# A change to a kernel

A Trainium2 kernel in Tile for eight cores. Each change is traced through the code before it is run; then its result is given, and at the end why.

## The inputs

From the reference program:

~~~python
kernel_name = 'mk_decoder_preln_d1_seqx_r8_ae37d6'
~~~

The reference program's inputs, by name, type and shape, before any split over the cores:

~~~text
x: bfloat16 [32, 64, 512]
ctx_4096: bfloat16 [32, 64, 512]
L0_attn_qkv_w: bfloat16 [12288, 512]
L0_attn_out_w: bfloat16 [512, 4096]
L0_attn_gate_w: bfloat16 [4096, 512]
L0_attn_norm_w: bfloat16 [4096]
L0_xattn_Wq: bfloat16 [64, 64]
L0_xattn_bq: bfloat16 [64]
L0_xattn_Wk: bfloat16 [64, 64]
L0_xattn_bk: bfloat16 [64]
L0_xattn_Wv: bfloat16 [64, 64]
L0_xattn_bv: bfloat16 [64]
L0_ffn_identity: bfloat16 [512, 512]
~~~

## The kernel

This version passes the check below.

~~~python
from contextlib import ExitStack
import ml_dtypes
import numpy as np
import concourse.bass as bass
import concourse.tile as tile
from concourse import mybir
BF = mybir.dt.bfloat16
F32 = mybir.dt.float32
ALU = mybir.AluOpType
ACT = mybir.ActivationFunctionType
AX = mybir.AxisListType
GROUPS = [list(range(8))]
ALL = ("core_a", "core_b", "hbm")
NJ = 4
NH = 4
def input_shard_spec():
    return {
        "L0_attn_qkv_w": (ALL, None),
        "L0_attn_gate_w": (ALL, None),
        "L0_attn_out_w": (None, ALL),
        "L0_attn_norm_w": (ALL,),
    }
def _constants():
    heads, layer, n_layers = 32, 1, 32
    base = 1.0 / 2.0 ** (8.0 / heads)
    factor = 1.0 - layer / (n_layers - 1 + 1e-5) + 1e-5
    slope = base ** (np.arange(heads) + 1.0) * factor
    p = np.arange(128)
    same = (p[:, None] // 64) == (p[None, :] // 64)
    diff = p[None, :] - p[:, None]
    keep = same & (diff >= 0)
    mask = np.where(keep[None], np.exp(-slope[:, None, None] * np.maximum(diff, 0)[None]), 0.0)
    mask = mask.reshape(8, NH, 128, 128).transpose(0, 2, 1, 3).reshape(8, 128, NH * 128)
    ident = np.eye(128)
    sel = np.zeros((128, 4, 128))
    for t in range(4):
        for c in range(16):
            sel[c::16, t, 4 * c + t] = 1.0
    twice = np.zeros((128, 128))
    twice[:64] = np.concatenate([np.eye(64), np.eye(64)], axis=1)
    common = np.concatenate([ident, sel.reshape(128, 512), twice], axis=1)
    return mask.astype(ml_dtypes.bfloat16), common.astype(ml_dtypes.bfloat16)
def kernel(tc, ins, outs):
    nc = tc.nc
    mask_np, common_np = _constants()
    mask_d = nc.inline_tensor(mask_np, name="decay_mask")
    common_d = nc.inline_tensor(common_np, name="ident_sel")
    x, ctx = ins["x"], ins["ctx_4096"]
    qkvw, gw, ow = ins["L0_attn_qkv_w"], ins["L0_attn_gate_w"], ins["L0_attn_out_w"]
    with ExitStack() as es:
        P = es.enter_context(tc.sbuf_pool(name="const", bufs=1))
        W = es.enter_context(tc.sbuf_pool(name="work", bufs=3))
        S = es.enter_context(tc.sbuf_pool(name="small", bufs=4))
        PS = es.enter_context(tc.psum_pool(name="psum", bufs=2))
        es.enter_context(nc.allow_non_contiguous_dma(reason="small parameter vectors"))
        ET = mybir.EngineType
        es.enter_context(tc.manual_schedule(engines={ET.PE, ET.Activation, ET.DVE, ET.SP}))
        common = P.tile([128, 768], BF, name="common")
        ident = common[:, 0:128]
        sel = common[:, 128:640].rearrange("p (t c) -> p t c", t=4)
        twice = common[:, 640:768]
        ctxs = P.tile([128, 4, 512], BF, name="ctxs")
        wqk = P.tile([128, 3, 128], BF, name="wqk")
        bqk = P.tile([128, 3], BF, name="bqk")
        uf = P.tile([128, 1], F32, name="uf")
        bvf = P.tile([128, 1], F32, name="bvf")
        xs = [P.tile([128, 4, 512], BF, name=f"xs{j}") for j in range(NJ)]
        xT = [P.tile([128, 4, 4, 128], BF, name=f"xT{j}") for j in range(NJ)]
        wqkT = P.tile([128, 4, 4, 256], BF, name="wqkT")
        wvT = P.tile([128, 4, 512], BF, name="wvT")
        gT = P.tile([128, 4, 512], BF, name="gT")
        oT = P.tile([128, 4, 512], BF, name="oT")
        iT = P.tile([128, 4, 512], BF, name="iT")
        nw = P.tile([128, 4], BF, name="nw")
        nwf = P.tile([128, 4], F32, name="nwf")
        mask = P.tile([128, 4, 128], BF, name="mask")
        xres = P.tile([128, 3, 512], BF, name="xres")
        ones = P.tile([128, 128], BF, name="ones")
        avg = P.tile([128, 128], BF, name="avg")
        mhalf = P.tile([128, 4], F32, name="mhalf")
        amat = P.tile([128, 128], BF, name="amat")
        wvp = P.tile([128, 128], BF, name="wvp")
        wvD = P.tile([128, 128], BF, name="wvD")
        PT = [P.tile([128, 4, 4, 128], BF, name=f"PT{j}") for j in range(NJ)]
        recv01 = P.tile([128, 514], BF, name="recv01")
        recv2 = P.tile([128, 514], BF, name="recv2")
        recv3 = P.tile([128, 2056], BF, name="recv3")
        gath01 = P.tile([128, 8, 512], BF, name="gath01")
        gath2 = P.tile([64, 8, 512], BF, name="gath2")
        gath3 = [P.tile([64, 8, 256], BF, name=f"gath3{h}") for h in range(2)]
        res01 = P.tile([128, 512], BF, name="res01")
        res2 = P.tile([128, 512], BF, name="res2")
        res3 = [P.tile([128, 256], BF, name=f"res3{h}") for h in range(2)]
        part = {}
        scr = P.tile([128, 1], F32, name="scr")
        warm = P.tile([128, 512], BF, name="warm")
        xv = x.rearrange("(j t h) c f -> j (h c) t f", j=4, t=4, h=2)
        nc.sync.dma_start(out=xs[0][:, 0], in_=xv[0][:, 0])
        nc.scalar.dma_start(out=xs[0][:, 1], in_=xv[0][:, 1])
        nc.gpsimd.dma_start(out=common[:, 0:128], in_=common_d[:, 0:128])
        nc.scalar.dma_start(out=xs[0][:, 2:4], in_=xv[0][:, 2:4])
        nc.vector.memset(warm[:], 0.0)
        nc.vector.memset(wqk[:], 0.0)
        nc.vector.memset(bqk[:], 0.0)
        nc.vector.memset(mhalf[:], -0.5)
        nc.vector.memset(ones[:], 1.0)
        nc.vector.memset(avg[:], 1.0 / 512.0)
        nc.vector.memset(wvD[:], 0.0)
        nc.vector.memset(ctxs[64:128], 0.0)
        nc.scalar.activation(out=nwf[:, 0:1], in_=mhalf[:, 0:1], func=ACT.Silu)
        for i in range(NH):
            nc.sync.dma_start_transpose(out=wvT[:, :, i * 128:(i + 1) * 128],
                                        in_=qkvw[i * 384 + 256:i * 384 + 384, :])
        for i in range(NH):
            nc.sync.dma_start_transpose(out=wqkT[:, :, i, :], in_=qkvw[i * 384:i * 384 + 256, :])
        nc.gpsimd.dma_start(out=mask[:], in_=mask_d[bass.ds(nc.gpsimd.partition_id(), 1), :, :].rearrange("o p (i n) -> (o p) i n", i=4))
        pid = nc.sync.partition_id()
        nc.sync.dma_start(out=xs[1][:], in_=xv[1])
        nc.sync.dma_start(out=ctxs[0:64], in_=ctx.rearrange("(j r) c f -> r c j f", j=4)[bass.ds(pid, 1)].rearrange("o c j f -> (o c) j f"))
        for k, n in enumerate(("L0_xattn_Wq", "L0_xattn_Wk", "L0_xattn_Wv")):
            nc.sync.dma_start(out=wqk[0:64, k, 0:64], in_=ins[n][:, :])
        for k, n in ((0, "L0_xattn_bq"), (2, "L0_xattn_bv")):
            nc.sync.dma_start(out=bqk[0:64, k:k + 1], in_=ins[n].rearrange("(p o) -> p o", o=1))
        nc.sync.dma_start_transpose(out=gT[:], in_=gw[:, :])
        nc.sync.dma_start(out=common[:, 128:768], in_=common_d[:, 128:768])
        nc.sync.dma_start(out=xs[2][:], in_=xv[2])
        nc.sync.dma_start(out=nw[:], in_=ins["L0_attn_norm_w"].rearrange("(i p) -> p i", p=128))
        nc.sync.dma_start(out=xs[3][:], in_=xv[3])
        nc.sync.dma_start_transpose(out=oT[:], in_=ow[:, :])
        def late_loads():
            nc.sync.dma_start_transpose(out=iT[:], in_=ins["L0_ffn_identity"][:, :])
            xrv = x.rearrange("(j r) c f -> r c j f", j=4)[bass.ds(pid, 1)].rearrange("o c j f -> (o c) j f")
            nc.sync.dma_start(out=xres[64:128, 0, :], in_=xrv[:, 1])
            nc.sync.dma_start(out=xres[0:64, 0, :], in_=xrv[:, 0])
            nc.sync.dma_start(out=xres[0:64, 1:3, :], in_=xrv[:, 2:4])
            for k in range(1, 3):
                nc.sync.dma_start(out=xres[64:128, k, :], in_=warm[64:128, :])
            nc.sync.dma_start(out=recv2[64:128, 0:512], in_=warm[64:128, :])
            nc.vector.memset(recv2[64:128, 512:514], 0.0)
        def warm_up(n, tag="mm", bufs=4):
            ps = PS.tile([128, 512], F32, name="pw", tag=tag, bufs=bufs)
            for k in range(n):
                nc.tensor.matmul(ps[:], lhsT=warm[:, 0:128], rhs=warm[:], start=k == 0, stop=k == n - 1)
        def rstd_of(var_ap, n, p, eps, scale, tag):
            t = S.tile([p, n], F32, name=f"ve_{tag}", tag=f"ve_{tag}")
            nc.vector.tensor_scalar(out=t[:], in0=var_ap, scalar1=scale, scalar2=eps, op0=ALU.mult, op1=ALU.add)
            r = S.tile([p, n], F32, name=f"rs_{tag}", tag=f"rs_{tag}")
            nc.gpsimd.tensor_tensor(out=r[:], in0=t[:], in1=mhalf[0:p, 0:n], op=ALU.pow)
            return r
        lnr = {}
        lst = {}
        def ln_stat(j, t):
            if t == 0:
                lst[j] = S.tile([128, 4, 6], F32, name="st4", bufs=2)
            nc.vector.bn_stats(out=lst[j][:, t, :], in_=xs[j][:, t, :])
            if t == 3:
                mv = S.tile([128, 4, 2], F32, name="mv4")
                for u in range(4):
                    nc.vector.bn_aggr(out=mv[:, u, :], in_=lst[j][:, u, :])
                r = rstd_of(mv[:, :, 1], 4, 128, 1e-5, 1.0, "x4")
                for u in range(4):
                    lnr[j, u] = (mv[:, u, 0:1], r[:, u:u + 1])
        def ln_stats(j, t0, n):
            mv = S.tile([128, n, 2], F32, name="mv", tag=f"mv{n}")
            st = S.tile([128, n, 6], F32, name="st", tag=f"st{n}")
            for t in range(n):
                nc.vector.bn_stats(out=st[:, t, :], in_=xs[j][:, t0 + t, :])
            for t in range(n):
                nc.vector.bn_aggr(out=mv[:, t, :], in_=st[:, t, :])
            r = rstd_of(mv[:, :, 1], n, 128, 1e-5, 1.0, f"x{n}")
            for t in range(n):
                lnr[j, t0 + t] = (mv[:, t, 0:1], r[:, t:t + 1])
        def ln_apply(j, t, dst):
            m, r = lnr[j, t]
            (nc.gpsimd if j > 1 else nc.vector).tensor_scalar(out=dst, in0=xs[j][:, t, :], scalar1=m, scalar2=r, op0=ALU.subtract, op1=ALU.mult)
        def ln_head(t):
            xn = W.tile([128, 512], BF, name="xn", bufs=2)
            ln_apply(0, t, xn[:])
            ps = PS.tile([128, 4, 128], BF, name="pxT", tag="sa", bufs=2)
            for k in range(4):
                nc.tensor.transpose(ps[:, k, :], xn[:, k * 128:(k + 1) * 128], ident)
            nc.scalar.copy(out=xT[0][:, t], in_=ps[:])
        xn4 = {}
        def ln_rows(j, t):
            if t == 0:
                xn4[j] = W.tile([128, 4, 512], BF, name="xn4", bufs=2)
            ln_apply(j, t, xn4[j][:, t, :])
            if t == 3:
                nc.sync.dma_start_transpose(out=xT[j][:].rearrange("p t k n -> p (t k) n"),
                                            in_=xn4[j][:].rearrange("p t f -> p (t f)"))
        def xattn_setup():
            tp = PS.tile([128, 258], F32, name="tp", tag="p2", bufs=2)
            nc.tensor.matmul(tp[:, 0:128], lhsT=wqk[:, 0, :], rhs=wqk[:, 1, :], start=True, stop=True)
            nc.tensor.matmul(tp[:, 128:256], lhsT=wqk[:, 2, :], rhs=ident, start=True, stop=True)
            nc.tensor.matmul(tp[:, 256:257], lhsT=wqk[:, 1, :], rhs=bqk[:, 0:1], start=True, stop=True)
            nc.vector.tensor_copy(out=amat[:], in_=tp[:, 0:128])
            nc.vector.tensor_copy(out=wvp[:], in_=tp[:, 128:256])
            nc.vector.tensor_copy(out=uf[:], in_=tp[:, 256:257])
        def xattn_setup2():
            tp = PS.tile([128, 132], F32, name="tp2", tag="p2", bufs=2)
            nc.tensor.matmul(tp[:, 0:64], lhsT=twice, rhs=wvp[:, 0:64], start=True, stop=True)
            nc.tensor.matmul(tp[:, 64:65], lhsT=twice, rhs=bqk[:, 2:3], start=True, stop=True)
            for h in range(2):
                nc.vector.tensor_copy(out=wvD[h * 64:(h + 1) * 64, h * 64:(h + 1) * 64], in_=tp[h * 64:(h + 1) * 64, 0:64])
            nc.vector.tensor_copy(out=bvf[:], in_=tp[:, 64:65])
        qk, prob = {}, {}
        def xattn_qk(j):
            q = W.tile([128, 512], BF, name="xq", bufs=3)
            ps = PS.tile([128, 512], F32, name="pqk", tag="p2", bufs=2)
            nc.tensor.matmul(ps[:], lhsT=amat[:], rhs=ctxs[:, j, :], start=True, stop=True)
            nc.vector.tensor_scalar(out=q[:], in0=ps[:], scalar1=uf[:], scalar2=None, op0=ALU.add)
            qk[j] = q
        def xattn_r(j, t):
            q = qk[j]
            if t == 0:
                prob[j] = (W.tile([128, 4, 512], BF, name="prob", tag="prob", bufs=2),
                           S.tile([128, 4], F32, name="psums"), S.tile([128, 4], F32, name="nmax"))
            pr, sm, nm = prob[j]
            ps = PS.tile([128, 512], F32, name="pR", tag="p2", bufs=2)
            nc.tensor.matmul(ps[:], lhsT=q[:, t * 128:(t + 1) * 128], rhs=ctxs[:, j, :], start=True, stop=True)
            nc.vector.tensor_reduce(out=nm[:, t:t + 1], in_=ps[:], axis=AX.X, op=ALU.max, negate=True)
            nc.scalar.activation(out=pr[:, t, :], in_=ps[:], func=ACT.Exp, bias=nm[:, t:t + 1], accum_out=sm[:, t:t + 1])
        def xattn_scale(j):
            pr, sm, nm = prob[j]
            rc = S.tile([128, 4], F32, name="prec")
            nc.vector.reciprocal(out=rc[:], in_=sm[:])
            for t in range(4):
                nc.vector.tensor_scalar(out=pr[:, t, :], in0=pr[:, t, :], scalar1=rc[:, t:t + 1], scalar2=None, op0=ALU.mult)
            if j < 2:
                nc.sync.dma_start_transpose(out=PT[j][:].rearrange("p t k n -> p (t k) n"),
                                            in_=pr[:].rearrange("p t f -> p (t f)"))
        def prob_transpose(j, t):
            ps = PS.tile([128, 4, 128], BF, name="pPT", tag="p2", bufs=2)
            for k in range(4):
                nc.tensor.transpose(ps[:, k, :], prob[j][0][:, t, k * 128:(k + 1) * 128], ident)
            nc.vector.tensor_copy(out=PT[j][:, t], in_=ps[:])
        qT, kT, gS, vS, GT, SQ, ST = {}, {}, {}, {}, {}, {}, {}
        def proj(j, lhs, func, scale, tag):
            ps = PS.tile([128, 512], F32, name="pj", tag="mm", bufs=4)
            for kk in range(4):
                nc.tensor.matmul(ps[:], lhsT=lhs[:, kk, :], rhs=xT[j][:, :, kk, :], start=kk == 0, stop=kk == 3)
            o = W.tile([128, 512], BF, name=f"o{tag}", tag=f"o{tag}", bufs=4 if tag == "g" else 3)
            nc.scalar.activation(out=o[:], in_=ps[:], func=func, scale=scale)
            return o
        def unit_qk(j, i):
            qT[j, i] = proj(j, wqkT[:, :, i, 0:128], ACT.Silu, 1.0, "q")
            kT[j, i] = proj(j, wqkT[:, :, i, 128:256], ACT.Silu, 1.0, "k")
        def unit_g(j, i):
            gS[j, i] = proj(j, gT[:, :, i * 128:(i + 1) * 128], ACT.Tanh, 0.5, "g")
        psV = {}
        def v_half(j, t, h):
            if h == 0:
                psV[j, t] = PS.tile([128, 512], F32, name="pv", tag="mm", bufs=4)
            sl = slice(h * 256, (h + 1) * 256)
            for kk in range(4):
                nc.tensor.matmul(psV[j, t][:, sl], lhsT=xT[j][:, t, kk, :], rhs=wvT[:, kk, sl], start=kk == 0, stop=kk == 3)
            if h == 1:
                v_done(j, t)
        def unit_v(j, t):
            psV[j, t] = PS.tile([128, 512], F32, name="pv", tag="mm", bufs=4)
            for kk in range(4):
                nc.tensor.matmul(psV[j, t][:], lhsT=xT[j][:, t, kk, :], rhs=wvT[:, kk, :], start=kk == 0, stop=kk == 3)
            v_done(j, t)
        def v_done(j, t):
            ps = psV[j, t]
            o = W.tile([128, 512], BF, name="ov", bufs=7)
            nc.scalar.activation(out=o[:], in_=ps[:], func=ACT.Silu)
            vS[j, t] = o
        def unit_s(j, i):
            ps = PS.tile([128, 4, 128], F32, name="pS", tag="sa")
            for t in range(4):
                sl = slice(t * 128, (t + 1) * 128)
                nc.tensor.matmul(ps[:, t, :], lhsT=kT[j, i][:, sl], rhs=qT[j, i][:, sl], start=True, stop=True)
            o = W.tile([128, 4, 128], BF, name="oS", bufs=4)
            nc.vector.tensor_tensor(out=o[:], in0=ps[:], in1=mask[:, i:i + 1, :].to_broadcast([128, 4, 128]), op=ALU.mult)
            ST[j, i] = o
        def unit_t(j, i, tag="sa"):
            ps = PS.tile([128, 512], F32, name="pA", tag=tag, bufs=2)
            for t in range(4):
                nc.tensor.matmul(ps[:, t * 128:(t + 1) * 128], lhsT=vS[j, t][:, i * 128:(i + 1) * 128],
                                 rhs=ST[j, i][:, t, :], start=True, stop=True)
            g = W.tile([128, 512], BF, name="GT", bufs=6)
            sq = W.tile([128, 512], BF, name="SQ", bufs=4)
            nc.vector.scalar_tensor_tensor(out=g[:], in0=gS[j, i][:], scalar=1.0, in1=ps[:], op0=ALU.add, op1=ALU.mult)
            nc.scalar.activation(out=sq[:], in_=ps[:], func=ACT.Square)
            GT[j, i], SQ[j, i] = g, sq
        psO = {}
        def unit_o(j, t, heads=range(NH)):
            if 0 in heads:
                psO[j, t] = PS.tile([128, 512], F32, name="pO", tag="mm", bufs=4)
            ps = psO[j, t]
            for i in heads:
                nc.tensor.matmul(ps[:], lhsT=GT[j, i][:].rearrange("p (n t) -> p t n", t=4)[:, t, :], rhs=oT[:, i, :],
                                 start=i == 0, stop=i == NH - 1)
            if NH - 1 in heads:
                dst = part[j][:, t, 0:512] if j < 3 else part[j][:, t * 512:(t + 1) * 512]
                if j in (1, 2) or t % 2:
                    nc.scalar.copy(out=dst, in_=ps[:])
                else:
                    nc.vector.tensor_copy(out=dst, in_=ps[:])
        def unit_ohead(j, i):
            for t in range(4):
                unit_o(j, t, (i,))
        def unit_ss(j):
            if j < 3:
                nc.vector.memset(part[j][:, :, 513:514], 0.0)
            ps = PS.tile([128, 4, 2], F32, name="pSS", tag="sa")
            for t in range(4):
                for i in range(NH):
                    nc.tensor.matmul(ps[:, t, 0:1], lhsT=SQ[j, i][:].rearrange("p (n t) -> p t n", t=4)[:, t, :], rhs=ones[:, 0:1],
                                     start=i == 0, stop=i == NH - 1)
            dst = part[j][:, :, 512:513] if j < 3 else part[j][:, 2048:2056].rearrange("p (t w) -> p t w", w=2)[:, :, 0:1]
            nc.vector.tensor_copy(out=dst, in_=ps[:, :, 0:1])
        cc = [None]
        def reduce_to(j, dst):
            with tc.collective(replica_groups=GROUPS, shared_outs=[dst], shared_ins=[part[j][:]], sems=1) as c:
                inc = c.remote_dma_broadcast_einops(dst, part[j][:], remote_sem=c.sems[0],
                                                    reduce="R (S c) t f -> S (c t) f", op=ALU.add)
                c.wait_inc(c.sems[0], inc, acquire=[dst], acquire_for_writing=[part[j][:]])
        def open_last():
            cc[0] = es.enter_context(tc.collective(
                replica_groups=GROUPS, shared_outs=[t[:] for t in (recv3, gath2, *gath3)], sems=5))
        def exchange():
            c = cc[0]
            for sem, sl in ((c.sems[0], slice(0, 1024)), (c.sems[4], slice(1024, 2056))):
                inc = c.remote_dma_broadcast_einops(recv3[:, sl], part[3][:, sl], remote_sem=sem,
                                                    rearrange="R (S c) f -> S (R c) f")
                c.wait_inc(sem, inc, acquire=[recv3[:, sl]])
        def gather(c, sem, dst, src):
            inc = c.remote_dma_broadcast_einops(dst, src, remote_sem=sem, repeat="R p f -> S p R f")
            c.wait_inc(sem, inc, acquire=[dst])
        ov = outs[0].rearrange("(j r) c f -> j c r f", j=NJ)
        def store(eng, j, src, sl=slice(0, 512)):
            eng.dma_start(out=ov[j][:, :, sl], in_=src)
        class Rows:
            pass
        def stats(src, n, tag):
            st = S.tile([n, 6], F32, name=f"st_{tag}", tag=f"st_{tag}")
            mv = S.tile([n, 2], F32, name=f"mv_{tag}", tag=f"mv_{tag}")
            nc.vector.bn_stats(out=st[:], in_=src)
            nc.vector.bn_aggr(out=mv[:], in_=st[:])
            return mv, rstd_of(mv[:, 1:2], 1, n, 1e-5, 1.0, tag)
        def transposed(src, n, tag):
            ps = PS.tile([128, 4, n], BF, name="psT", tag="p2", bufs=2)
            for t in range(4):
                nc.tensor.transpose(ps[:, t, :], src[:, t * 128:(t + 1) * 128], ident[0:n, 0:n])
            o = W.tile([128, 4, n], BF, name=tag, tag=f"{tag}{n}", bufs=1)
            nc.scalar.copy(out=o[:], in_=ps[:])
            return o
        def p2_x1(b):
            n = b.n
            rs = rstd_of(b.recv[:, 512:513], 1, n, 1e-5, 1.0 / 4096.0, f"s{n}")
            b.x1 = W.tile([n, 512], BF, name="x1", tag=f"x1{n}", bufs=1)
            nc.vector.scalar_tensor_tensor(out=b.x1[:], in0=b.recv[:, 0:512], scalar=rs[:], in1=b.xres, op0=ALU.mult, op1=ALU.add)
        def p2_tr1(b):
            b.x1T = transposed(b.x1, b.n, "x1T")
            b.mv1, b.r1 = stats(b.x1[:], b.n, f"y{b.n}")
        def p2_attn(b):
            ps = PS.tile([b.n, 512], F32, name="psX", tag="p2", bufs=2)
            w = 128 // len(b.js)
            for t in range(4):
                for h, j in enumerate(b.js):
                    nc.tensor.matmul(ps[h * w:(h + 1) * w, :], lhsT=b.x1T[:, t, h * w:(h + 1) * w],
                                     rhs=PT[j][:, :, t, :], start=t == 0, stop=t == 3)
            b.yn = W.tile([b.n, 512], BF, name="yn", tag=f"yn{b.n}", bufs=1)
            nc.vector.tensor_scalar(out=b.yn[:], in0=ps[:], scalar1=b.mv1[:, 0:1], scalar2=b.r1[:], op0=ALU.subtract, op1=ALU.mult)
        def p2_o(b):
            n = b.n
            ps = PS.tile([n, 512], F32, name="psV", tag="p2", bufs=2)
            nc.tensor.matmul(ps[:], lhsT=wvD[0:n, 0:n], rhs=b.yn[:], start=True, stop=True)
            b.x2 = W.tile([n, 512], BF, name="x2", tag=f"x2{n}", bufs=1)
            nc.vector.scalar_tensor_tensor(out=b.x2[:], in0=ps[:], scalar=bvf[0:n, :], in1=b.x1[:], op0=ALU.add, op1=ALU.add)
        def p2_tr2(b):
            b.x2T = transposed(b.x2, b.n, "x2T")
            b.mv2, b.r2 = stats(b.x2[:], b.n, f"z{b.n}")
        def p2_ffn(b):
            ps = PS.tile([b.n, 512], F32, name="psF", tag="p2", bufs=2)
            for t in range(4):
                nc.tensor.matmul(ps[:], lhsT=b.x2T[:, t, :], rhs=iT[:, t, :], start=t == 0, stop=t == 3)
            nc.vector.scalar_tensor_tensor(out=b.res[:], in0=ps[:], scalar=b.r2[:], in1=b.x2[:], op0=ALU.mult, op1=ALU.add)
        def p2_out01(b):
            with tc.collective(replica_groups=GROUPS, shared_outs=[gath01[:]], sems=1) as c:
                gather(c, c.sems[0], gath01[:], b.res[:])
            for h in range(2):
                store(nc.sync, h, gath01[h * 64:(h + 1) * 64])
        def p2_out2(b):
            gather(cc[0], cc[0].sems[1], gath2[:], b.res[0:64, :])
            store(nc.sync, 2, gath2[:])
        b01, b2 = Rows(), Rows()
        b01.n, b01.js, b01.recv, b01.xres, b01.res = 128, (0, 1), recv01, xres[:, 0, :], res01
        b2.n, b2.js, b2.recv, b2.xres, b2.res = 128, (2,), recv2, xres[:, 1, :], res2
        def tail():
            HS = (slice(0, 256), slice(256, 512))
            ps = [PS.tile([128, 256], F32, name="psY", tag="mm", bufs=4) for _ in range(2)]
            def add(t, h):
                nc.tensor.matmul(ps[h][:], lhsT=sel[:, t, :], rhs=recv3[:, t * 512 + h * 256:t * 512 + h * 256 + 256],
                                 start=t == 0, stop=t == 3)
            for t in range(2):
                for h in range(2):
                    add(t, h)
            psS = PS.tile([128, 2], F32, name="psS", tag="sa", bufs=2)
            for t in range(4):
                nc.tensor.matmul(psS[:], lhsT=sel[:, t, :], rhs=recv3[:, 2048 + 2 * t:2050 + 2 * t], start=t == 0, stop=t == 3)
            for h in range(2):
                for t in range(2, 4):
                    add(t, h)
            rs = rstd_of(psS[:, 0:1], 1, 128, 1e-5, 1.0 / 4096.0, "s128")
            x1 = W.tile([128, 512], BF, name="x1", tag="x1t", bufs=1)
            x1b = W.tile([128, 512], BF, name="x1b", bufs=1)
            x1T = W.tile([128, 4, 128], BF, name="x1T", tag="x1Tt", bufs=1)
            st = S.tile([128, 2, 6], F32, name="st1t")
            mv1 = S.tile([128, 2], F32, name="mv_y128", tag="mv_y128")
            for h in range(2):
                nc.vector.scalar_tensor_tensor(out=x1[:, HS[h]], in0=ps[h][:], scalar=rs[:], in1=xres[:, 2, HS[h]],
                                               op0=ALU.mult, op1=ALU.add)
            warm_up(3)
            for h in range(2):
                psx = PS.tile([128, 2, 128], BF, name="psT", tag="p2", bufs=2)
                for t in range(2):
                    lo = (2 * h + t) * 128
                    nc.tensor.transpose(psx[:, t, :], x1[:, lo:lo + 128], ident)
                nc.scalar.copy(out=x1T[:, 2 * h:2 * h + 2], in_=psx[:])
            for h in range(2):
                nc.vector.bn_stats(out=st[:, h, :], in_=x1[:, HS[h]])
            nc.vector.bn_aggr(out=mv1[:], in_=st[:].rearrange("p a b -> p (a b)"))
            r1 = rstd_of(mv1[:, 1:2], 1, 128, 1e-5, 1.0, "y128")
            nc.scalar.activation(out=x1b[:], in_=x1[:], func=ACT.Identity, bias=bvf[:])
            psA = PS.tile([128, 512], F32, name="psX", tag="sa", bufs=2)
            for t in range(4):
                nc.tensor.matmul(psA[:], lhsT=x1T[:, t, :], rhs=PT[3][:, :, t, :], start=t == 0, stop=t == 3)
            yn = W.tile([128, 512], BF, name="yn", tag="ynt", bufs=1)
            for h in range(2):
                nc.vector.tensor_scalar(out=yn[:, HS[h]], in0=psA[:, HS[h]], scalar1=mv1[:, 0:1], scalar2=r1[:],
                                        op0=ALU.subtract, op1=ALU.mult)
            psX = [PS.tile([128, 512], F32, name="psX2", tag="mm", bufs=4) for _ in range(2)]
            psT = PS.tile([128, 4, 128], F32, name="psX2T", tag="p2", bufs=2)
            for p in psX:
                nc.tensor.matmul(p[:], lhsT=ident, rhs=x1b[:], start=True, stop=False, skip_group_check=True)
            for t in range(4):
                nc.tensor.matmul(psT[:, t, :], lhsT=x1b[:, t * 128:(t + 1) * 128], rhs=ident,
                                 start=t == 0, stop=False, skip_group_check=True)
            for h in range(2):
                nc.tensor.matmul(psX[0][:, HS[h]], lhsT=wvD[:], rhs=yn[:, HS[h]], start=False, stop=h == 1,
                                 skip_group_check=True)
                for t in (2 * h, 2 * h + 1):
                    nc.tensor.matmul(psT[:, t, :], lhsT=yn[:, t * 128:(t + 1) * 128], rhs=wvD[:],
                                     start=False, stop=t == 3, skip_group_check=True)
            nc.tensor.matmul(psX[1][:], lhsT=wvD[:], rhs=yn[:], start=False, stop=True, skip_group_check=True)
            x2T = W.tile([128, 4, 128], BF, name="x2T", tag="x2Tt", bufs=1)
            nc.scalar.copy(out=x2T[:], in_=psT[:])
            mv2, r2 = stats(psX[0][:], 128, "z128")
            x2 = W.tile([128, 512], BF, name="x2", tag="x2t", bufs=1)
            nc.scalar.copy(out=x2[:], in_=psX[1][:])
            c = cc[0]
            for h in range(2):
                sl = slice(h * 256, (h + 1) * 256)
                psF = PS.tile([128, 256], F32, name="psF", tag="sa", bufs=2)
                for t in range(4):
                    nc.tensor.matmul(psF[:], lhsT=x2T[:, t, :], rhs=iT[:, t, sl], start=t == 0, stop=t == 3)
                nc.vector.scalar_tensor_tensor(out=res3[h][:], in0=psF[:], scalar=r2[:], in1=x2[:, sl], op0=ALU.mult, op1=ALU.add)
                gather(c, c.sems[2 + h], gath3[h][:], res3[h][0:64, :])
                store(nc.scalar if h == 0 else nc.sync, 3, gath3[h][:], sl)
        def weights_o():
            nc.vector.tensor_scalar(out=nwf[:], in0=nw[:], scalar1=0.5, scalar2=None, op0=ALU.mult)
            for i in range(NH):
                nc.gpsimd.tensor_scalar(out=oT[:, i, :], in0=oT[:, i, :], scalar1=nwf[:, i:i + 1], scalar2=None, op0=ALU.mult)
        def ffn_setup():
            ps = PS.tile([128, 512], F32, name="psI", tag="p2", bufs=2)
            for t in range(4):
                nc.tensor.matmul(ps[:], lhsT=avg[:], rhs=iT[:, t, :], start=t == 0, stop=t == 3)
            for t in range(4):
                nc.vector.tensor_tensor(out=iT[:, t, :], in0=iT[:, t, :], in1=ps[:], op=ALU.subtract)
        side = {}
        def beside(key, fn, *a):
            side.setdefault(key, []).append((fn, a))
        def step(key, fn, *a):
            fn(*a)
            for f, b in side.get(key, ()):
                f(*b)
        def exp_table():
            nc.scalar.activation(out=scr[:], in_=mhalf[:, 0:1], func=ACT.Exp)
        def spread(j, keys_s, keys_r):
            for t in range(4):
                beside(keys_s[t], ln_stat, j, t)
            for t in range(4):
                beside(keys_r[t], ln_rows, j, t)
        beside((0, "Q2"), xattn_setup)
        beside((1, "V3"), late_loads)
        spread(1, [(0, "Q0")] * 2 + [(0, "Q1")] * 2, [(0, "Q2")] * 4)
        beside((0, "Q3"), xattn_setup2)
        beside((0, "Q3"), xattn_qk, 0)
        beside((0, "Q3"), xattn_qk, 1)
        beside((2, "V1"), xattn_qk, 2)
        beside((3, "V0"), xattn_qk, 3)
        rs = [(j, t) for j in range(4) for t in range(4)]
        slots = [(0, k) for k in ("G2", "T1", "G3")]
        slots += [(1, k) for k in ("G0", "O0", "G1", "O1", "G2")]
        slots += [(2, "G1"), (2, "G3")] + [(3, f"O{t}") for t in range(4)] + [(3, "G0"), (3, "G1")]
        beside((3, "O0"), exp_table)
        for (j, t), key in zip(rs, slots):
            beside(key, xattn_r, j, t)
            if t == 3:
                beside(key if j < 3 else (3, "G2"), xattn_scale, j)
        for t in range(4):
            beside((3, ("O2", "O3", "G0", "G1")[t]), prob_transpose, 2, t)
            beside((3, f"Q{t}"), prob_transpose, 3, t)
        beside((0, "G2"), weights_o)
        spread(2, [(1, f"V{t}") for t in range(4)], [(1, "Q0")] * 4)
        spread(3, [(1, f"Q{t}") for t in range(4)], [(1, "Q3")] * 4)
        beside((2, "Q1"), ffn_setup)
        beside((2, "V2"), reduce_to, 0, recv01[0:64, :])
        beside((2, "O3"), reduce_to, 1, recv01[64:128, :])
        beside((3, "O3"), reduce_to, 2, recv2[0:64, :])
        for fn, key in zip((p2_x1, p2_tr1, p2_attn, p2_o, p2_tr2, p2_ffn, p2_out01),
                           ((2, "Q2"), (2, "Q3"), (2, "G0"), (2, "G2"), (2, "G3"), (3, "V1"), (3, "V2"))):
            beside(key, fn, b01)
        beside((3, "G0"), open_last)
        for fn, key in zip((p2_x1, p2_tr1, p2_attn, p2_o, p2_tr2, p2_ffn, p2_out2),
                           ((3, "G3"), (3, "Q0"), (3, "Q1"), (3, "Q2"), (3, "Q3"), (3, "X"), (3, "X"))):
            beside(key, fn, b2)
        for j in range(3):
            beside((j, "Q3"), exp_table)
        warm_up(10)
        ln_stats(0, 0, 1)
        ln_stats(0, 1, 1)
        ln_head(0)
        warm_up(2)
        ln_stats(0, 2, 1)
        ln_head(1)
        v_half(0, 0, 0)
        ln_stats(0, 3, 1)
        v_half(0, 1, 0)
        ln_head(2)
        v_half(0, 0, 1)
        v_half(0, 1, 1)
        ln_head(3)
        step((0, "V2"), unit_v, 0, 2)
        step((0, "V3"), unit_v, 0, 3)
        for j in range(NJ):
            if j:
                for t in range(4):
                    step((j, f"V{t}"), unit_v, j, t)
                    if t == 0:
                        unit_t(j - 1, 3)
                part[j - 1] = W.tile([128, 4, 514], BF, name="part", bufs=2)
            if j > 1:
                for t in range(4):
                    if t == 2:
                        unit_ss(j - 1)
                    step((j, f"O{t}"), unit_o, j - 1, t)
            if j < NJ - 1:
                for i in range(NH):
                    step((j, f"Q{i}"), unit_qk, j, i)
                    if i:
                        unit_s(j, i - 1)
                for i in range(NH):
                    step((j, f"G{i}"), unit_g, j, i)
                    if i == 0:
                        unit_s(j, 3)
                    else:
                        step((j, f"T{i - 1}"), unit_t, j, i - 1)
                    if j == 1:
                        if i == 1:
                            unit_ss(j - 1)
                        step((j, f"O{i}"), unit_o, j - 1, i)
            else:
                for i in range(NH):
                    step((j, f"G{i}"), unit_g, j, i)
                for i in range(NH):
                    step((j, f"Q{i}"), unit_qk, j, i)
                    if i:
                        unit_s(j, i - 1)
                    if i > 1:
                        unit_t(j, i - 2)
        j = NJ - 1
        part[j] = W.tile([128, 2056], BF, name="part", bufs=2)
        nc.vector.memset(part[j][:, 2048:2056], 0.0)
        unit_ohead(j, 0)
        unit_s(j, 3)
        unit_t(j, 2, "p2")
        unit_ohead(j, 1)
        unit_t(j, 3)
        unit_ohead(j, 2)
        unit_ohead(j, 3)
        unit_ss(j)
        step((j, "X"), exchange)
        warm_up(1)
        tail()
~~~

## The check

Each version is built for the chip and then run in the instruction-level simulator with its race detector on. The run must end, and the outputs must be finite and agree with the reference within bounds. A version can fail by a data race, a semaphore race, a deadlock, NaN or inf, wrong values, a read of memory that it has not written, or a refusal by the build. The simulator fills memory that was never written with NaN and refuses most reads of bytes that still belong to an earlier tile. Tile gives a tile its slot at its first write; tiles of one tag take their slots in the order in which the code first writes them, while other ready work may be reordered; a deadlock over slots is found when the kernel is built. The race detector takes semaphore waits and drains, with what follows from them, as order. Queue order serves between TensorE's matmuls and transposes, except in the row-tile case below; on another engine it does not order a compute instruction's write after an earlier compute instruction's read, whatever the distance. It also counts as data races, when nothing orders them, two engines on one PSUM bank and 32-partition quadrant, reads included; two matmuls from different row tiles of one tiling mode into one bank and quadrant; and two Pool instructions in which different Q7 cores both read or both write the same 16 partitions, the cores being counted from each operand's start partition. A wait on an engine's compute instruction covers its earlier compute instructions. Most reads of SBUF or PSUM bytes last written under another tensor's name are refused, padding included.

## Change 1, to the kernel above

~~~diff
--- before.py
+++ after.py
@@ -489,7 +489,7 @@
         spread(1, [(0, "Q0")] * 2 + [(0, "Q1")] * 2, [(0, "Q2")] * 4)
         beside((0, "Q3"), xattn_setup2)
         beside((0, "Q3"), xattn_qk, 0)
-        beside((0, "Q3"), xattn_qk, 1)
+        beside((0, "G0"), xattn_qk, 1)
         beside((2, "V1"), xattn_qk, 2)
         beside((3, "V0"), xattn_qk, 3)
         rs = [(j, t) for j in range(4) for t in range(4)]
@@ -500,9 +500,9 @@
         for (j, t), key in zip(rs, slots):
             beside(key, xattn_r, j, t)
             if t == 3:
-                beside(key if j < 3 else (3, "G2"), xattn_scale, j)
+                beside(key if j < 3 else (3, "G3"), xattn_scale, j)
         for t in range(4):
-            beside((3, ("O2", "O3", "G0", "G1")[t]), prob_transpose, 2, t)
+            beside((3, ("O3", "G0", "G1", "G2")[t]), prob_transpose, 2, t)
             beside((3, f"Q{t}"), prob_transpose, 3, t)
         beside((0, "G2"), weights_o)
         spread(2, [(1, f"V{t}") for t in range(4)], [(1, "Q0")] * 4)
@@ -560,7 +560,7 @@
                     else:
                         step((j, f"T{i - 1}"), unit_t, j, i - 1)
                     if j == 1:
-                        if i == 1:
+                        if i == 2:
                             unit_ss(j - 1)
                         step((j, f"O{i}"), unit_o, j - 1, i)
             else:
~~~

### Trace

1. The hunks in order.
 - Hunk 1: `xattn_qk(1)` moves from key (0,"Q3") to (0,"G0"); it touches tags `p2` and `xq`, and `ctxs[:,1]`.
 - Hunk 2a: `xattn_scale(3)` moves from (3,"G2") to (3,"G3"); it touches `prob[3]`, `psums` and `prec`.
 - Hunk 2b: `prob_transpose(2,t)` moves from O2,O3,G0,G1 to O3,G0,G1,G2; it touches tag `p2` and `PT[2]`.
 - Hunk 3: for j=1, `unit_ss(0)` runs at i==2 instead of i==1; it touches tag `sa` (`pSS`), `SQ[0,0..3]` and `part[0]` columns 512 and 513.

2. Hunk 1. Is q[1] written before it is read? `slots` puts `xattn_r(1,0)` at (1,"O0"), long after (0,"G0"). `xq` has bufs=3 and only three earlier-or-equal tiles j=0,1,2 precede j=3. The operands `amat` and `uf` come from `xattn_setup` at (0,"Q2"), and `ctxs` is loaded or zeroed beforehand. The single p2 tile is evacuated by the DVE `tensor_scalar`. This closes.

3. Hunk 2a. `slots` maps (3,0)..(3,3) to (3,"O2"),(3,"O3"),(3,"G0"),(3,"G1"). All four Exp sums therefore exist before (3,"G3"). In the last trip the G loop precedes the Q loop, so the scale still precedes `prob_transpose(3,0)` at (3,"Q0"). No reader sees unscaled probabilities.

4. Hunk 2b. `xattn_scale(2)` sits at (3,"O1"), the slot of (2,3), so it precedes O3. The last transpose is at (3,"G2"). `PT[2]` is first read by `p2_attn(b2)` at (3,"Q1"). Both `prob` slots, for j=2 and j=3, are live together, and bufs=2 allows that. Each `pPT` is freed by a DVE copy. This order holds.

5. Hunk 3, the data side. `part[0]` gets columns 512 and 513 at i=2, and `reduce_to(0)` comes at (2,"V2"). The values are available in time on paper, so the remaining question is slots.

6. Count `SQ`: `sq = W.tile([128, 512], BF, name="SQ", bufs=4)`. The writers in code order are unit_t(0,0), (0,1), (0,2) in the G loop of j=0, then unit_t(0,3) after V0 of j=1. That fills four slots. The fifth is `SQ[1,0]`, from unit_t(1,0) at step T0, i=1 of j=1. The only readers of `SQ[0,i]` are the matmuls of `unit_ss(0)`, `lhsT=SQ[j, i][:]...`. The Square of unit_t(1,0) thus cannot write until `unit_ss(0)` has run.

7. Does the passing code already carry that inversion, and why does it end? `sa` has two slots, since `PS` has bufs=2 and mm 4 + sa 2 + p2 2 fills the 8 banks. The old sequence on `sa` is pS(1,2), pS(1,3), pA(1,0), pSS(0). At i=0, `unit_s(1,3)` writes pS(1,3), which the DVE multiply by `mask` into `oS` frees. pA(1,0) takes pS(1,2)'s slot, and pSS takes pS(1,3)'s. No `SQ` slot is needed for that, so `unit_ss(0)` runs, `SQ[0,*]` is released, and the Square of unit_t(1,0) then proceeds.

8. The new sequence on `sa`. In i=1: step G1, unit_t(1,0) with pA(1,0), step O1. In i=2: step G2, then `step((j, "T1"), unit_t, 1, 1)` with pA(1,1), and only afterwards `unit_ss(0)` with pSS. The sequence is pS(1,2), pS(1,3), pA(1,0), pA(1,1), pSS. pA(1,0) takes pS(1,2)'s slot and pA(1,1) takes pS(1,3)'s. pSS needs pA(1,0) or pA(1,1) to be released.

9. What releases them? pA(1,0) has two readers: the DVE `scalar_tensor_tensor` into GT, and `nc.scalar.activation(out=sq[:], in_=ps[:], func=ACT.Square)`. GT has 6 slots and holds (0,0..3),(1,0),(1,1), so it does not block. The Square writes `SQ[1,0]`, which waits on a slot of `SQ[0,*]`. Those slots are freed only by the `unit_ss(0)` matmuls, whose first write waits for an `sa` slot. pA(1,1) needs `SQ[1,1]`, with the same dependence.

10. Could other work break the ring? No other `sa` tile lies between: `ln_head` is finished, xattn and p2 functions use `p2`, and projections use `mm`. Reordering does not help, because tiles of one tag are first written in code order, so pSS stays behind pA(1,1). ScalarE is also listed in `tc.manual_schedule`, so the tanh of G2 queues behind the stuck Square.

11. Forecast: hunks 1 and 2 look sound. Hunk 3 makes pSS wait on an `sa` slot, the slot on Square, Square on an `SQ` slot, and that slot on pSS. The ring exists on every schedule, and it should be found over slots while the kernel is built.

Verdict before the run: it deadlocks (chance of passing: 3 in 100).

### Result

The version deadlocked.

~~~text
concourse.bass_interp.DeadlockException: Deadlock detected!
Tile SQ_727 (needed by I-729, InstActivation from kernel.py::285) is waiting for a slot of tag 'SQ' (without tag= or offset=, a tile's tag is its name) of pool 'work' (bufs=4); all of that tag's slots are held by SQ_453, SQ_481, SQ_505, SQ_523.
Tile pSS_768 (needed by I-769, InstMatmult from kernel.py::310) is waiting for a slot of tag 'sa' of pool 'psum' (bufs=2); all of that tag's slots are held by pA_721, pA_758.
If the tiles on a line above must be live at the same time, raise bufs= for their tag or give some of them another tag.
Core 0, ins I-735, InstTensorCopy from kernel.py::298 deadlocked waiting for instruction I-729, InstActivation from kernel.py::285 to start in instruction I-735
Core 0, ins I-739, InstActivation from kernel.py::222 deadlocked waiting for instruction I-735, InstTensorCopy from kernel.py::298 to start in instruction I-739
Core 0, ins I-746, InstActivation from kernel.py::243 deadlocked waiting for instruction I-739, InstActivation from kernel.py::222 to start in instruction I-746
Core 0, ins I-750, InstActivation from kernel.py::222 deadlocked waiting for instruction I-746, InstActivation from kernel.py::243 to start in instruction I-750
Core 0, ins I-752, InstReciprocal from kernel.py::226 deadlocked waiting for instruction I-739, InstActivation from kernel.py::222 to complete in instruction I-752
Core 0, ins I-752, InstReciprocal from kernel.py::226 deadlocked waiting for instruction I-750, InstActivation from kernel.py::222 to complete in instruction I-752
Core 0, ins I-753, InstTensorScalarPtr from kernel.py::228 deadlocked waiting for instruction I-752, InstReciprocal from kernel.py::226 to complete in instruction I-753
Core 0, ins I-754, InstTensorScalarPtr from kernel.py::228 deadlocked waiting for instruction I-752, InstReciprocal from kernel.py::226 to complete in instruction I-754
[cut]
~~~

## Trying a fix

Steps 6 to 9 found it: `SQ_727` is `SQ[1,0]`, its four holders are `SQ[0,0..3]`; `pSS_768` waits behind `pA_721` and `pA_758`, `pA(1,0)` and `pA(1,1)`. Both Squares precede the moved `unit_ss(0)`, so six `SQ` slots supply 4 + 2 and keep the move.

~~~diff
--- before.py
+++ after.py
@@ -281,5 +281,5 @@
                                  rhs=ST[j, i][:, t, :], start=True, stop=True)
             g = W.tile([128, 512], BF, name="GT", bufs=6)
-            sq = W.tile([128, 512], BF, name="SQ", bufs=4)
+            sq = W.tile([128, 512], BF, name="SQ", bufs=6)
             nc.vector.scalar_tensor_tensor(out=g[:], in0=gS[j, i][:], scalar=1.0, in1=ps[:], op0=ALU.add, op1=ALU.mult)
             nc.scalar.activation(out=sq[:], in_=ps[:], func=ACT.Square)
~~~

Both Squares can write before `unit_ss(0)`, so `pA(1,0)` is released and `pSS` gets its slot. `SQ[1,2]` then follows the sums' reads. `GT` still fits its six tiles here, and its seventh waits on O3 as in the passing kernel. The space added is 2 KiB per partition, to roughly 192 KiB of about 208 KiB. Hunks 1 and 2 keep their producers ahead of readers; a hidden fault there is the remaining risk. Chance of passing: 91 in 100.

The patched version passed the check.

The pass confirms that six `SQ` slots end the ring; the patched version was not run on a chip. The patch cures the fault: it adds no order, keeps the whole change and gives up 2 KiB per partition. It does not show that six are needed; by the code a fifth slot would already release `pA(1,0)`. No run tested hunks 1 and 2 alone.

## Why change 1 failed

The deciding rule comes from the stated check: tiles of one tag are first written in code order, so `pSS` cannot pass `pA(1,1)` on `sa`. Before the change `unit_ss(0)` ran at `i == 1`, when only `pA(1,0)` stood before `pSS`; the other `sa` slot was that of `pS(1,3)`, which the multiply by `mask` frees without an `SQ` slot.

On a chip. The build stops while the instructions are being ordered, so no program exists and nothing reaches a chip.

The trace in hindsight. The forecast was right. Steps 6 to 9 decided it, and they hold: the `SQ` count, the old and new `sa` sequences and the releases.

Step 10's remark that the tanh queues behind the Square was not needed for the ring. The first result settles that no reordering broke it. The patched version's pass supports steps 2 to 4 on the `xattn_qk`, `xattn_scale` and `prob_transpose` moves, because those moves stay in place, though only together with the rest.

To carry over. When a reader that frees one tag's tiles is moved later in code order, count the tiles of every tag first written before it. Check whether the reader's own output tile now waits behind tiles whose release needs the slots that it frees.
